# A change to a kernel

A Trainium2 kernel in raw Bass. Each change is traced through the code before it is run; then its result is given, and at the end why.

## The inputs

The reference program's inputs, by name, type and shape:

~~~text
x: float32 [16, 512, 256]
adj: int32 [16, 512, 512]
L0_gnn_Wq: float32 [256, 256]
L0_gnn_Wk: float32 [256, 256]
L0_gnn_Wv: float32 [256, 256]
L0_gnn_Wg: float32 [256, 512]
L0_gnn_bg: float32 [256]
L0_ffn_router_w: float32 [256, 8]
L0_ffn_Wg: float32 [8, 256, 512]
L0_ffn_Wu: float32 [8, 256, 512]
L0_ffn_Wd: float32 [8, 512, 256]
L0_ffn_Sg: float32 [256, 512]
L0_ffn_Su: float32 [256, 512]
L0_ffn_Sd: float32 [512, 256]
~~~

## The kernel

This version passes the check below. Parts that the changes do not touch are left out, as marked.

~~~python
from contextlib import ExitStack
import concourse.bass as bass
from concourse import mybir
P = 128
F32 = mybir.dt.float32
F32R = mybir.dt.float32r
BF16 = mybir.dt.bfloat16
I32 = mybir.dt.int32
U32 = mybir.dt.uint32
ALU = mybir.AluOpType
ACT = mybir.ActivationFunctionType
AX_X = mybir.AxisListType.X
LN_EPS = 1e-5
# ... lines 14 to 26 stand in the diff
    NT = N // P
    NH = 8
    DK = D // NH
    KF = D // P
    HPT = P // DK
    SCALE = float(DK) ** -0.5
# ... lines 33 to 43 stand in the diff
            return ctx.enter_context(nc.sbuf_tensor(name, shape, dt))
        def sem(name):
            return sems.enter_context(nc.semaphore(name))
        banks = [ctx.enter_context(nc.psum_tensor(f"bank{i}", [P, 512], F32)) for i in range(8)]
        S = banks[0:2]
        T = banks[2:4]
        C = banks[4:6]
        G = banks[6:8]
        xn = sb("xn", [P, NT, D])
        xp = sb("xp", [P, NT, D])
        xnp = sb("xnp", [P, NT, D])
        adj_i = sb("adj_i", [P, 2, N], I32)
        bias_q = [sb(f"bias_q{s}", [P, NT, N], BF16) for s in range(2)]
        xt_h = [sb(f"xt_h{s}", [P, KF, N], F32R) for s in range(2)]
        xt_l = [sb(f"xt_l{s}", [P, KF, N], F32R) for s in range(2)]
        QH, QL, KH, KL = range(4)
# ... lines 60 to 71 stand in the diff
        diff = sb("diff", [P, NT, D])
        x1 = sb("x1", [P, NT, D])
        W0, W1, WE, WT = D, D + 1, D + 2, D + 3
        wqkv_h = sb("wqkv_h", [P, KF, 3 * D], F32R)
        wqkv_l = sb("wqkv_l", [P, KF, 3 * D], F32R)
# ... lines 77 to 98 left out
        rstd = sb("rstd", [P, NT])
        rstd2 = sb("rstd2", [P, NT])
# ... lines 101 to 114 left out
        s_set = sem("s_set")
# ... lines 116 to 123 left out
        g_full = sem("g_full")
        g_hi = sem("g_hi")
        g_free = sem("g_free")
        s_ref = [sem(f"s_ref{h}") for h in range(NH)]
        s_full = sem("s_full")
        s_done = sem("s_done")
        p_exp = sem("p_exp")
        t_full = sem("t_full")
        t_free = sem("t_free")
# ... lines 133 to 138 stand in the diff
        s_rstd2 = sem("s_rstd2")
        s_xn2 = sem("s_xn2")
        s_st = sem("s_st")
        s_rt = sem("s_rt")
        s_el = sem("s_el")
# ... lines 144 to 146 left out
        s_held_pe, s_held_dve, s_held_pool, s_held_sp = (sem(f"s_held_{e}") for e in ("pe", "dve", "pool", "sp"))
# ... lines 148 to 167 left out
        UNITS = {p: name for name, p in sorted(UNIT_AT.items(), key=lambda x: x[1])}
# ... lines 169 to 171 left out
        def has(b, name, att, pre, post):
            kind = name[0]
            return late(b) if kind == "R" else post if kind in "CZXL" else pre
        def late(b):
            return b >= 2 if isinstance(b, int) else True
        def unit(b, name):
            return (b + 1) * NU + ORDER.index(name)
        def bank(par, name):
            return G[(par * NU + ORDER.index(name)) % 2]
        def hi_index(b, name):
            return (b + 1) * len(HI) + HI.index(name)
        def iterations(eng, body):
# ... lines 184 to 187 left out
            with eng.Fori(1, (NB - 2) // 2) as i:
                body(i * 2 + 1, 0, True, True, True)
                body(i * 2 + 2, 1, True, True, True)
            body(NB - 1, 0, True, False, True)
            body(NB, 1, False, False, True)
        def behind(b, p, lag, att):
            if p >= lag:
# ... lines 195 to 200 stand in the diff
        def _(sp):
            sp.dma_start(xn[:, :, :], x_t[0]).then_inc(s_x, 16)
            sp.dma_start(z[:, 0:3, :].rearrange("p i d -> p (i d)").rearrange("p (k n) -> p k n", k=1),
                         wqkv[0:P, :].rearrange("(k p) n -> p k n", p=P)).then_inc(s_w, 16)
            sp.dma_start(diff[:, 0:3, :].rearrange("p i d -> p (i d)").rearrange("p (k n) -> p k n", k=1),
                         wqkv[P:2 * P, :].rearrange("(k p) n -> p k n", p=P)).then_inc(s_w, 16)
            sp.dma_start(x1[:, :, :], wgate.rearrange("(k p) n -> p k n", p=P)).then_inc(s_w, 16)
            sp.dma_start(rw[:, :, :], router_w.rearrange("(k p) e -> p k e", p=P)).then_inc(s_w, 16)
            sp.dma_start(bgt[:, :], bg.rearrange("(o d) -> o d", o=1).to_broadcast([P, D])).then_inc(s_w, 16)
            def body(b, par, att, pre, post):
                B = b + 1
                A = b - 1
                if pre:
                    if not isinstance(B, int) or B > 0:
                        sp.wait_ge(g_full, unit(b - 1, "P1") + 1)
                        sp.wait_ge(s_xnst, B * 16)
                        sp.dma_start(xn[:, :, :], x_t[bass.ds(B, 1)].rearrange("o p i d -> p (o i) d")
# ... lines 218 to 221 left out
                if post:
                    sp.wait_ge(s_d, A * 2)
                    sp.wait_ge(s_xnst, A * 16 + 16)
                    dyn = not isinstance(A, int)
                    sp.dma_start(xp[:, :, :], x_t[bass.ds(A, 1)].rearrange("o p i d -> p (o i) d")
                                 if dyn else x_t[A]).then_inc(s_xp, 16)
# ... lines 228 to 239 stand in the diff
                    for r in {6: [0, 1, 2, 3], 7: [4, 5, 6, 7]}.get(h, []):
# ... lines 241 to 247 stand in the diff
                        for rows, (a, c) in enumerate([(QH, KH), (QL, KH), (QH, KL)]):
                            sp.dma_start(f32(stack[DK * rows:DK * rows + DK, r, :, :]),
                                         f32(qk[DK * j:DK * j + DK, m, a:c + 1:c - a, :])).then_inc(s_ref[r], 16)
                    dyn = not isinstance(A, int)
                    if h == 6 and post:
                        sp.wait_ge(s_mix, A * 2 + 2)
                        sp.dma_start(x1_t[bass.ds(A, 1)].rearrange("o p i d -> p (o i) d")
                                     if dyn else x1_t[A], x1[:, :, :]).then_inc(s_st, 16)
                    if h == 7 and post:
                        sp.wait_ge(g_free, unit(b, "X1") + 1)
# ... lines 258 to 261 left out
            sp.wait_ge(s_st, NB * 32)
        @block.tensor
        def _(pe):
            pe.wait_ge(s_const, 9)
            def split(out, lh, ll, rh, rl, first, last):
                pe.matmul(out, lh, rh, start=first, stop=False)
                pe.matmul(out, lh, rl, start=False, stop=False)
                return pe.matmul(out, ll, rh, start=False, stop=last)
            def turn(out, src, kf):
                for i in range(NT):
                    last = pe.transpose(out[:, P * i:P * i + P], src[:, i, P * kf:P * kf + P], ident[:, :])
                return last
            def do_unit(b, par, name):
                B, A = b + 1, b - 1
                o = bank(par, name)
                k = int(name[1])
                s = par
                if not (isinstance(b, int) and b == -1 and ORDER.index(name) == 0):
                    pe.wait_ge(g_free, unit(b, name) - 1)
                if name[0] == "P":
                    pe.wait_ge(s_xn, B * NT + NT)
# ... lines 283 to 289 stand in the diff
                        last = split(o[:, :], wqkv_h[:, kf, c0:c0 + P], wqkv_l[:, kf, c0:c0 + P],
                                     xt_h[s][:, kf, :], xt_l[s][:, kf, :], kf == 0, kf == KF - 1)
                elif name[0] == "V":
                    for ii in range(2):
                        i = 2 * k + ii
                        for kf in range(KF):
                            last = split(o[:, D * ii:D * ii + D], xt_h[s][:, kf, P * i:P * i + P],
# ... lines 297 to 304 stand in the diff
                    pe.matmul(o[:, 0:D], ones2[0:2, :], bg2[0:2, :], start=True, stop=False)
                    for kf in range(KF):
                        split(o[:, 0:D], xt_h[s][:, kf, tok], xt_l[s][:, kf, tok],
                              wg_h[:, KF + kf, :], wg_l[:, KF + kf, :], False, False)
                    for kf in range(KF):
                        last = split(o[:, 0:D], ct_h[:, kf, tok], ct_l[:, kf, tok],
                                     wg_h[:, kf, :], wg_l[:, kf, :], False, kf == KF - 1)
                elif name[0] == "X":
                    pe.wait_ge(s_xn2, A * NT + NT)
                    last = turn(o, xn2, k)
                elif name[0] == "L":
                    pe.wait_ge(g_free, unit(b, "X1") + 1)
                    zt = z[:, :, :].rearrange("p i d -> p (i d)")
                    for i in range(NT):
                        for kf in range(KF):
                            last = pe.matmul(o[:, E * i:E * i + E], zt[:, N * kf + P * i:N * kf + P * i + P],
                                             rw[:, kf, :], start=kf == 0, stop=kf == KF - 1)
                elif name[0] == "R":
                    pe.wait_ge(s_rt, (b - 2) * RT + RT_MB)
                    for i in range(NT):
# ... lines 325 to 327 left out
                        last = pe.matmul(o[:, E * i:E * i + E], ones_b[:, :], msum[:, :], start=False, stop=True)
                last.then_inc(g_full, 1)
            def body(b, par, att, pre, post):
                here = 1 - par
                for h in range(NH):
                    for t in range(NT):
# ... lines 334 to 344 stand in the diff
                            n = eb * POS + ep
                            pe.wait_ge(p_exp, n + 1)
                            if not isinstance(eb, int) or eb > 0 or ep >= 2:
                                pe.wait_ge(t_free, n - 1)
                            for kt in range(NT):
                                last = pe.transpose(T[ep % 2][:, P * kt:P * kt + P],
                                                    pf[ep % RING][:, P * kt:P * kt + P], ident[:, :])
                            last.then_inc(t_full, 1)
                        if p in UNITS:
                            name = UNITS[p]
                            if has(b, name, att, pre, post):
                                do_unit(b, par, name)
                            else:
# ... lines 358 to 375 stand in the diff
        def _(act):
            act.wait_ge(s_w, 80)
            zf = z[:, :, :].rearrange("p i d -> p (i d)")
            df = diff[:, :, :].rearrange("p i d -> p (i d)")
            act.activation(wqkv_h[:, 0, :], zf[:, 0:3 * D], ACT.Copy).then_inc(s_set, 1)
            act.activation(wqkv_h[:, 1, :], df[:, 0:3 * D], ACT.Copy).then_inc(s_set, 1)
            act.activation(wg_h[:, :, :], x1[:, :, :], ACT.Copy).then_inc(s_set, 1)
            def evacuate(b, par, name):
                B, A = b + 1, b - 1
                o = bank(par, name)
                k = int(name[1])
                act.wait_ge(g_full, unit(b, name) + 1)
                if name[0] in "VZXL":
                    act.wait_ge(g_free, unit(b, name))
                if name[0] == "P":
                    act.activation(xt_h[par][:, k, :], o[:, :], ACT.Copy).then_inc(g_hi, 1)
                elif name[0] in "QK":
                    if name == "Q0":
                        for h in range(NH):
                            act.wait_ge(s_ref[h], B * 48)
# ... lines 396 to 403 stand in the diff
                    act.activation(z[:, k, :], o[:, 0:D], ACT.Tanh, scale=0.5).then_inc(g_free, 1)
                elif name[0] == "C":
                    act.activation(ct_h[:, k, :], o[:, :], ACT.Copy).then_inc(g_hi, 1)
                elif name[0] == "X":
                    act.wait_ge(s_mix, A * 2 + 1)
                    act.activation(zf[:, N * k:N * k + N], o[:, :], ACT.Copy).then_inc(g_free, 1)
                elif name[0] == "L":
                    act.wait_ge(s_rt, A * RT)
                    act.activation(lg[:, :, :], o[:, 0:NT * E].rearrange("p (i e) -> p i e", e=E),
                                   ACT.Copy).then_inc(g_free, 1)
            def second_choice(A):
                act.wait_ge(s_rt, A * RT + RT_DL)
                act.activation(el[:, :], dl[:, :], ACT.Exp).then_inc(s_el, 1)
            def att_before(b):
                return not isinstance(b, int) or b >= 1
            def body(b, par, att, pre, post):
                A = b - 1
                for h in range(NH):
                    for t in range(NT):
                        p = h * NT + t
                        if p - 1 in UNITS:
# ... lines 425 to 427 left out
                            elif has(b, name, att, pre, post):
                                evacuate(b, par, name)
                            else:
                                act.wait_ge(g_full, unit(b, name) + 1)
                                if name in HI:
                                    act.wait_ge(g_hi, hi_index(b, name))
                                else:
                                    act.wait_ge(g_free, unit(b, name))
                                act.nop().then_inc(g_hi if name in HI else g_free, 1)
                        eb, ep, was = behind(b, p, EVAC, att)
# ... lines 438 to 453 stand in the diff
            second_choice(NB - 1)
        @block.vector
        def _(dve):
            zf = z[:, :, :].rearrange("p i d -> p (i d)")
# ... lines 458 to 466 stand in the diff
                dve.tensor_copy(iota_e[:, :], iota_i[:, :]).then_inc(s_rt0, 1)
# ... lines 468 to 474 stand in the diff
                dve.tensor_tensor(bg2[:, :], bgt[:, :], f32(bgh[:, :]), ALU.subtract).then_inc(s_lo, 1)
                dve.wait_ge(s_lo, 4)
                dve.tensor_copy(bg2[0:1, :], bgh[0:1, :]).then_inc(s_lo, 1)
                dve.wait_ge(s_lo, 5)
                dve.wait_ge(s_rt0, 4)
                dve.nop().then_inc(s_set, 2)
            def low(b, par, name):
                B, A = b + 1, b - 1
                o = bank(par, name)
# ... lines 484 to 486 left out
                else:
                    dve.wait_ge(g_full, unit(b, name) + 1)
                dve.wait_ge(g_free, unit(b, name))
                if name[0] == "P":
                    dve.tensor_tensor(xt_l[par][:, k, :], o[:, :], f32(xt_h[par][:, k, :]), ALU.subtract).then_inc(g_free, 1)
                elif name[0] in "QK":
                    hi, lo = (QH, QL) if name[0] == "Q" else (KH, KL)
                    dve.tensor_tensor(qk[:, k, lo, :], o[:, :], f32(qk[:, k, hi, :]), ALU.subtract).then_inc(g_free, 1)
                elif name[0] == "C":
                    dve.tensor_tensor(ct_l[:, k, :], o[:, :], f32(ct_h[:, k, :]), ALU.subtract).then_inc(g_free, 1)
                elif name[0] == "R":
                    dve.tensor_tensor(posb[:, :, :], o[:, 0:NT * E].rearrange("p (i e) -> p i e", e=E),
                                      start_e[:, :].rearrange("p (o e) -> p o e", o=1).to_broadcast([P, NT, E]),
                                      ALU.add).then_inc(g_free, 1)
            def skip(b, name):
                if name in HI:
                    dve.wait_ge(g_hi, hi_index(b, name) + 1)
                else:
                    dve.wait_ge(g_full, unit(b, name) + 1)
                dve.wait_ge(g_free, unit(b, name))
                dve.nop().then_inc(g_free, 1)
# ... lines 508 to 510 left out
                    dve.bn_stats(st[:, i, :], src[:, i, :]).then_inc(s, 1)
            def variance(st, m, va, s, base):
                dve.wait_ge(s, base + NT)
                dve.nop().then_inc(s_held_dve, 1)
                for i in range(NT):
# ... lines 516 to 536 stand in the diff
                    dve.max(mx8[:, i, :], lg[:, i, :]).then_inc(s_rt, 1)
                dve.wait_ge(s_rt, rt + RT_MAX)
                dve.nop().then_inc(s_held_dve, 1)
                for i in range(NT):
                    dve.max_index(ix8[:, i, :], mx8[:, i, :], lg[:, i, :]).then_inc(s_rt, 1)
                dve.wait_ge(s_rt, rt + RT_IX)
                dve.tensor_copy(ef[:, :, :], ix8[:, :, 0:2]).then_inc(s_rt, 1)
            def mark(A):
# ... lines 545 to 547 left out
                dve.tensor_tensor(oh, ef[:, :, :].rearrange("p i (k o) -> p (i k) o", o=1)
                                  .to_broadcast([P, 2 * NT, E]),
                                  iota_e[:, :].rearrange("p (o e) -> p o e", o=1)
                                  .to_broadcast([P, 2 * NT, E]), ALU.is_equal).then_inc(s_rt, 1)
# ... lines 552 to 558 left out
            def weigh(A):
                rt = A * RT
                wv = xn2[:, :, W0:W1 + 1]
# ... lines 562 to 565 left out
                dve.reciprocal(wv[:, :, 0], ea[:, :]).then_inc(s_rt, 1)
                dve.wait_ge(s_rt, rt + RT_W0)
                dve.tensor_copy(xn2[:, :, WE], ef[:, :, 0]).then_inc(s_rt, 1)
                dve.tensor_scalar(xn2[:, :, WT], xn2[:, :, WT], float(N), None, ALU.add).then_inc(s_rt, 1)
                dve.tensor_tensor(wv[:, :, 1], el[:, :], wv[:, :, 0], ALU.mult).then_inc(s_rt, 1)
            def place(b, par):
                rt = (b - 2) * RT
                dve.wait_ge(g_full, unit(b, "R0") + 1)
                low(b, par, "R0")
                dve.tensor_tensor(msum[:, :], msum[:, :], msd[:, :], ALU.add).then_inc(s_rt, 1)
                dve.wait_ge(g_free, unit(b, "R0") + 1)
                oh = onehot[:, :, :].rearrange("p (i k) e -> p i k e", k=2)
                dve.tensor_tensor(pick[:, :, :, :], oh, posb[:, :, :].rearrange("p i (o e) -> p i o e", o=1)
                                  .to_broadcast([P, NT, 2, E]), ALU.mult).then_inc(s_rt, 1)
# ... lines 580 to 585 left out
            def body(b, par, att, pre, post):
                B, A = b + 1, b - 1
                for h in range(NH):
                    for t in range(NT):
                        p = h * NT + t
# ... lines 591 to 603 stand in the diff
                            name = UNITS[p - 2]
                            if name[0] in "PQKC" and has(b, name, att, pre, post):
# ... lines 606 to 614 stand in the diff
                        if pre and p == DVE_AT["var"]:
                            dve.wait_ge(s_xn, B * NT)
                            variance(stats, mv, vr, s_stat, B * (2 * NT + 1))
                        if isinstance(b, int) and b == -1 and p == UNIT_AT["P1"] + 2:
                            prepare()
                        if pre and p in (DVE_AT["bias0"], DVE_AT["bias1"]):
                            k = 0 if p == DVE_AT["bias0"] else 1
                            dve.wait_ge(s_adj, B * 32 + 16 * k + 16)
                            if not isinstance(b, int) or b >= 1:
                                dve.wait_ge(s_done, b * POS)
                            dve.tensor_scalar(bias_q[par][:, 2 * k:2 * k + 2, :], adj_i[:, :, :], 0.0, MASKED,
                                              ALU.is_equal, ALU.mult).then_inc(s_bias, 1)
                        if post and p == DVE_AT["gate"]:
                            dve.wait_ge(g_free, unit(b, "Z3") + 1)
                            dve.wait_ge(s_d, A * 2 + 2)
                            dve.scalar_tensor_tensor(out=df[:, :], in0=zf[:, :], scalar=1.0, in1=df[:, :],
                                                     op0=ALU.add, op1=ALU.mult).then_inc(s_mix, 1)
                        if post and p == DVE_AT["x1"]:
                            dve.wait_ge(s_mix, A * 2 + 1)
                            x1f = x1[:, :, :].rearrange("p i d -> p (i d)")
                            dve.scalar_tensor_tensor(out=x1f, in0=df[:, :], scalar=0.5, in1=x1f,
                                                     op0=ALU.mult, op1=ALU.add).then_inc(s_mix, 1)
                        if post and p == DVE_AT["stat2"]:
                            dve.wait_ge(s_mix, A * 2 + 2)
                            statistics(x1, stats2, s_stat2, A * (2 * NT + 1))
# ... lines 640 to 647 stand in the diff
                            weigh(b - 2)
# ... lines 649 to 654 stand in the diff
        @block.gpsimd
        def _(pool):
            for m in (ident, ident_b):
                pool.memset(m[:, :], 0.0).then_inc(s_const, 1)
            pool.memset(below[:, :], 1.0).then_inc(s_const, 1)
# ... lines 660 to 662 left out
            for m in (ident, ident_b):
# ... lines 664 to 670 left out
            def scatter(A, j):
                if j == 0:
                    pool.wait_ge(s_rt, A * RT + RT_IDX)
                    pool.nop().then_inc(s_held_pool, 1)
                i, k = j // 2, j % 2
                pool.indirect_dma_start(
                    out=xg_dram, out_offset=bass.IndirectOffsetOnAxis(ap=idx[:, i, k:k + 1], axis=0),
                    in_=xn2[:, i, :], in_offset=None).then_inc(s_scat, 16)
            def body(b, par, att, pre, post):
                B, A = b + 1, b - 1
                for p in range(POS):
                    if p in SCATTER_AT and (b >= 2 if isinstance(b, int) else True):
                        scatter(b - 2, SCATTER_AT[p])
                    if pre and p == POOL_AT["rstd"]:
                        pool.wait_ge(s_stat, B * (2 * NT + 1) + 2 * NT + 1)
                        pool.wait_ge(s_xn, B * NT)
                        pool.tensor_tensor(rstd[:, :], vr[:, :], mhalf[:, :], ALU.pow).then_inc(s_rstd, 1)
                    if pre and p == POOL_AT["xn"]:
                        pool.wait_ge(s_rstd, B + 1)
                        pool.nop().then_inc(s_held_pool, 1)
                        for i in range(NT):
# ... lines 692 to 707 stand in the diff
                        pool.tensor_tensor(rstd2[:, :], vr2[:, :], mhalf[:, :], ALU.pow).then_inc(s_rstd2, 1)
                    if post and p == POOL_AT["xn2"]:
                        pool.wait_ge(s_rstd2, A + 1)
                        pool.wait_ge(s_scat, A * 16 * 2 * NT)
                        pool.nop().then_inc(s_held_pool, 1)
                        for i in range(NT):
                            pool.tensor_scalar(xn2[:, i, 0:D], x1[:, i, :], mv2[:, i, 0:1], rstd2[:, i:i + 1],
                                               ALU.subtract, ALU.mult).then_inc(s_xn2, 1)
            iterations(pool, body)
def ffn_phase(nc, sems, w_dram, xt2_dram, x1_dram, xg_dram, out, ident, msum, xn2, idx, s_scat, nb, region,
              experts, inter):
    D = out.shape[1]
# ... lines 720 to 722 left out
    NT = BLOCK // P
# ... lines 724 to 735 left out
    with ctx:
        def sb(name, shape, dt=F32):
            return ctx.enter_context(nc.sbuf_tensor(name, shape, dt))
        def sem(name):
            return sems.enter_context(nc.semaphore(name))
        banks = [ctx.enter_context(nc.psum_tensor(f"fbank{i}", [P, 512], F32)) for i in range(8)]
        GB, UB, TB, OB = banks[0:2], banks[2:4], banks[4:6], banks[6:8]
# ... lines 743 to 806 left out
        g_full = sem("g_fullb")
# ... lines 808 to 814 left out
        s_held_dve, s_held_pool, s_held_sp = (sem(f"f_held_{e}") for e in ("dve", "pool", "sp"))
# ... lines 816 to 840 left out
        def _(pool):
# ... lines 842 to 853 left out
            for j in range(2 * NT):
                pool.indirect_dma_start(
                    out=xg_dram, out_offset=bass.IndirectOffsetOnAxis(ap=idx[:, j // 2, j % 2:j % 2 + 1], axis=0),
                    in_=xn2[:, j // 2, :], in_offset=None).then_inc(s_scat, 16)
# ... lines 858 to 863 left out
            def add(n, s, first):
# ... lines 865 to 872 left out
                pool.nop().then_inc(s_held_pool, 1)
# ... lines 874 to 887 left out
        def _(sp):
# ... lines 889 to 914 left out
            def body(n, s, shared, before, after):
# ... lines 916 to 925 left out
                if after is not None:
# ... lines 927 to 930 left out
                    sp.nop().then_inc(s_held_sp, 1)
                    if after:
                        load_shared(n + 1, 1 - s)
                    else:
# ... lines 935 to 938 left out
                        if not before:
                            sp.wait_ge(s_tk, (n - SH) * TK)
                            sp.nop().then_inc(s_held_sp, 1)
# ... lines 942 to 958 left out
        def _(pe):
            def turn(n, s):
                pe.wait_ge(s_xb[s], (n - s) * 8 + 16)
                for k in range(KF):
                    if not isinstance(n, int) or n > SH:
                        pe.wait_ge(x_lo, n * 2 + k - 1)
                    for i in range(NT):
                        last = pe.transpose(TB[k][:, P * i:P * i + P], xb[s][:, i, P * k:P * k + P], ident[:, :])
                    last.then_inc(x_full, 1)
            def split(out_, lh, ll, rh, rl, first, last):
                pe.matmul(out_, lh, rh, start=first, stop=False)
                pe.matmul(out_, lh, rl, start=False, stop=False)
                return pe.matmul(out_, ll, rh, start=False, stop=last)
            def gate_up(n, s, m, shared):
# ... lines 973 to 976 left out
                for w, (bank, free, full) in enumerate([(GB, s_sg, g_full), (UB, s_am, u_full)]):
# ... lines 978 to 981 left out
                    for k in range(KF):
                        c = CH * w + inter * k + P * m
                        last = split(bank[m % 2][:, :], wh[ws][:, c:c + P], wl[ws][:, c:c + P],
                                     xh[s][:, k, :], xl[s][:, k, :], k == 0, k == KF - 1)
                    last.then_inc(full, 1)
            def down(n, s, shared):
# ... lines 988 to 990 left out
                for j in range(2):
# ... lines 992 to 995 left out
                    for ii in range(2):
                        i = 2 * j + ii
                        for m in range(MT):
                            c = 2 * CH + D * m
                            last = split(OB[j][:, D * ii:D * ii + D], ah[s][:, m, P * i:P * i + P],
                                         al[s][:, m, P * i:P * i + P], wh[ws][:, c:c + D], wl[ws][:, c:c + D],
                                         m == 0, m == MT - 1)
                    last.then_inc(y_full, 1)
            pe.wait_ge(s_ones, 1)
            pe.matmul(OB[0][:, 0:experts], fones[:, :], msum[:, :], start=True, stop=True).then_inc(s_cnt, 1)
            def body(n, s, shared, before, after):
                gate_up(n, s, 0, shared)
                gate_up(n, s, 1, shared)
                if after is False:
                    turn(n + 1, 1 - s)
# ... lines 1011 to 1017 left out
        def _(act):
            def high(n, s, shared):
# ... lines 1020 to 1023 left out
                for k in range(KF):
                    if not shared:
                        act.wait_ge(x_full, (n - SH) * 2 + k + 1)
                    act.activation(xh[s][:, k, :], flat(s)[:, BLOCK * k:BLOCK * k + BLOCK] if shared else TB[k][:, :],
                                   ACT.Copy).then_inc(x_hi, 1)
            def out_(n, s, first):
# ... lines 1030 to 1034 left out
                for j in range(2):
                    act.wait_ge(y_full, n * 2 + j + 1)
                    for ii in range(2):
                        i = 2 * j + ii
                        last = act.activation(yb[s][:, i, :], OB[j][:, D * ii:D * ii + D], ACT.Copy,
                                              scale=wt[s][:, i:i + 1])
                    last.then_inc(s_y[j], 1)
            def silu(n, s, m):
                k0 = n * MT + m
                act.wait_ge(g_full, k0 + 1)
# ... lines 1045 to 1048 left out
                act.activation(ah[s][:, m, :], am[m % 2][:, :], ACT.Copy).then_inc(s_ah, 1)
# ... lines 1050 to 1062 left out
        def _(dve):
# ... lines 1064 to 1068 left out
            def over(a, shape, pattern):
                return a.rearrange(pattern, o=1).to_broadcast(shape)
# ... lines 1071 to 1086 left out
            def mul(n, s, m):
# ... lines 1088 to 1092 left out
                dve.tensor_tensor(am[m % 2][:, :], sg[m % 2][:, :], UB[m % 2][:, :], ALU.mult).then_inc(s_am, 1)
# ... lines 1094 to 1103 left out
            def take(n, s):
# ... lines 1105 to 1111 left out
                dve.nop().then_inc(s_held_dve, 1)
# ... lines 1113 to 1116 left out
                dve.scalar_tensor_tensor(out=wa[:, :], in0=xb[s][:, :, WE], scalar=own[:, 0:1], in1=xb[s][:, :, W0],
                                         op0=ALU.is_equal, op1=ALU.mult).then_inc(s_tk, 1)
                dve.scalar_tensor_tensor(out=wb[:, :], in0=xb[s][:, :, WE], scalar=own[:, 0:1], in1=xb[s][:, :, W1],
                                         op0=ALU.not_equal, op1=ALU.mult).then_inc(s_tk, 1)
                dve.wait_ge(s_tk, t0 + 4)
                dve.tensor_tensor(wt[s][:, :], wa[:, :], wb[:, :], ALU.add).then_inc(s_tk, 1)
            def count_blocks():
# ... lines 1124 to 1132 left out
                dve.tensor_scalar(est[:, :], ef[:, :], float(region), None, ALU.mult).then_inc(s_k, 1)
                dve.tensor_scalar(jr[:, :], jf[:, :], float(BLOCK), None, ALU.mult).then_inc(s_k, 1)
# ... lines 1135 to 1140 left out
                chain(dve.tensor_tensor_scan(cum[:, :], ones_e[:, :], nblk[:, :], 0.0, ALU.mult, ALU.add))
                chain(dve.tensor_tensor(base[:, :], cum[:, :], nblk[:, :], ALU.subtract))
                chain(dve.scalar_tensor_tensor(out=shift[:, :], in0=base[:, :], scalar=float(BLOCK), in1=est[:, :],
                                               op0=ALU.mult, op1=ALU.subtract))
# ... lines 1145 to 1154 left out
            def tables():
                dve.tensor_tensor(tstart[:, :], cnt[:, :], est[:, :], ALU.add).then_inc(s_k, 1)
                dve.tensor_scalar(trf[:, :], ge1[:, :, experts - 1], float(UNUSED), None, ALU.mult).then_inc(s_k, 1)
                chain(dve.tensor_tensor(rows[:, :, :], rows[:, :, :], ge0[:, :, :], ALU.mult))
                dve.tensor_tensor(ge1[:, :, :], ge0[:, :, :], over(ef[:, :], [P, NR, experts], "p (o e) -> p o e"),
                                  ALU.mult).then_inc(s_k, 1)
# ... lines 1161 to 1201 left out
def program(nc, x, adj, wqkv, wgate, bg, router_w, w_all, out):
# ... lines 1203 to 1212 left out
    with ExitStack() as ctx:
        def sb(name, shape, dt=F32):
            return ctx.enter_context(nc.sbuf_tensor(name, shape, dt))
        ident = sb("ident", [P, P])
        msum = sb("msum", [P, experts], BF16)
        xn2 = sb("xn2", [P, n // P, XW])
        idx = sb("idx", [P, n // P, 2], U32)
        s_scat = ctx.enter_context(nc.semaphore("s_scat"))
        attention_phase(nc, ctx, x, adj, wqkv, wgate, bg, router_w, xn_dram, x1_dram, xt2_dram, xg_dram,
                        ident, msum, xn2, idx, s_scat, region)
        ffn_phase(nc, ctx, w_all, xt2_dram, x1_dram, xg_dram, out, ident, msum, xn2, idx, s_scat, nb, region,
                  experts, inter)
def kernel(x, adj, L0_gnn_Wq, L0_gnn_Wk, L0_gnn_Wv, L0_gnn_Wg, L0_gnn_bg, L0_ffn_router_w,
# ... lines 1226 to 1233 left out
    arrays = {
        "x": np.asarray(x),
        "adj": np.asarray(adj),
        "wqkv": np.concatenate([np.asarray(w).T for w in (L0_gnn_Wq, L0_gnn_Wk, L0_gnn_Wv)], axis=1),
        "wgate": np.asarray(L0_gnn_Wg).T,
# ... lines 1239 to 1254 left out
~~~

## The check

Each version is built for the chip and then run in the instruction-level simulator with its race detector on. The run must end, and the outputs must be finite and agree with the reference within bounds. A version can fail by a data race, a semaphore race, a deadlock, NaN or inf, wrong values, a read of memory that it has not written, or a refusal by the build. The simulator fills memory that was never written with NaN and refuses most reads of bytes that still belong to an earlier tile.

## Change 1, to the kernel above

~~~diff
--- before.py
+++ after.py
@@ -14,13 +14,13 @@
 MASKED = -1e30
 BLOCK = 512
 XW = 256 + 4
-UNIT_AT = {"R0": 1, "C0": 6, "C1": 7, "Z0": 10, "Z1": 11, "Z2": 12, "Z3": 13, "P0": 14, "P1": 15, "Q0": 18,
-           "K0": 19, "Q1": 20, "K1": 21, "V0": 22, "V1": 23, "X0": 24, "X1": 25, "L0": 28}
-ACT_AT = {"exp": 0}
-DVE_AT = {"mark": 0, "weigh": 2, "place": 3, "stat": 4, "var": 5, "bias0": 8, "gate": 15, "x1": 16,
-          "stat2": 17, "var2": 18, "bias1": 20, "choose": 30}
-POOL_AT = {"rstd": 6, "xn": 7, "diff": 9, "x1": 11, "rstd2": 19, "xn2": 20}
-SCATTER_AT = {3: 0, 4: 1, 5: 2, 10: 3, 12: 4, 13: 5, 14: 6, 15: 7}
+UNIT_AT = {"R0": 4, "C0": 9, "C1": 10, "Z0": 13, "Z1": 14, "Z2": 15, "Z3": 16, "P0": 17, "P1": 18, "Q0": 20,
+           "K0": 21, "Q1": 22, "K1": 23, "V0": 24, "V1": 25, "X0": 28, "X1": 29, "L0": 31}
+ACT_AT = {"exp": 3}
+DVE_AT = {"choose": 1, "mark": 2, "weigh": 4, "place": 6, "stat": 9, "var": 10, "bias0": 12, "gate": 18, "x1": 19,
+          "stat2": 20, "var2": 21, "bias1": 26}
+POOL_AT = {"rstd": 11, "xn": 12, "diff": 9, "x1": 14, "rstd2": 22, "xn2": 23}
+SCATTER_AT = {7: 0, 8: 1, 15: 2, 16: 3, 17: 4, 18: 5, 19: 6, 20: 7}
 def attention_phase(nc, sems, x, adj, wqkv, wgate, bg, router_w, xn_dram, x1_dram, xt2_dram, xg_dram,
                     ident, msum, xn2, idx, s_scat, region):
     NB, N, D = x.shape
@@ -33,11 +33,13 @@
     E = router_w.shape[1]
     TURN = 2
     EVAC = 2
-    PV = 4
-    NORM = 2 * NT
+    PV = 10
+    BACK = 22
     RING = 4
+    GRP = 4
+    TB_ = 2 * GRP
+    HALF = 2 * P
     POS = NH * NT
-    VW = DK + 2
     ctx = ExitStack()
     with ctx:
         def sb(name, shape, dt=F32):
@@ -60,12 +62,14 @@
         qk = sb("qk", [P, KF, 4, N], F32R)
         stack = sb("stack", [P, NH, 2, N], F32R)
         SR = 3 * DK
-        v = [sb(f"v{s}", [P, NT, NH, VW]) for s in range(2)]
+        v = [sb(f"v{s}", [P, NT, NH, DK]) for s in range(2)]
         pf = [sb(f"pf{i}", [P, N]) for i in range(RING)]
-        pt = [sb(f"pt{i}", [P, NT, P]) for i in range(RING)]
+        pt = [sb(f"pt{i}", [P, GRP, NT, HALF]) for i in range(2)]
+        ct = [sb(f"ct{i}", [P, N]) for i in range(2)]
         nmax = sb("nmax", [P, RING])
-        rden = sb("rden", [P, NH, NT])
-        c_tok = [sb(f"c_tok{s}", [P, NT, D]) for s in range(2)]
+        den = sb("den", [P, 2, NT, GRP])
+        rden = sb("rden", [P, 2, NT, GRP])
+        c_tok = sb("c_tok", [P, NT, D])
         ct_h = sb("ct_h", [P, KF, N], F32R)
         ct_l = sb("ct_l", [P, KF, N], F32R)
         z = sb("z", [P, NT, D])
@@ -133,6 +137,8 @@
         pv = sem("pv")
         s_norm = sem("s_norm")
         s_den = sem("s_den")
+        s_ct = sem("s_ct")
+        b_full = sem("b_full")
         s_d = sem("s_d")
         s_mix = sem("s_mix")
         s_stat2 = sem("s_stat2")
@@ -195,6 +201,8 @@
                 return b, p - lag, att
             before = att if not isinstance(b, int) else 0 < b <= NB
             return b - 1, p - lag + POS, before
+        def tile_of(p):
+            return p // 16, p // 8 % 2, p % GRP, 2 * (p // 8 % 2) + p % 8 // GRP
         def f32(t):
             return t.bitcast(F32)
         @block.sync
@@ -228,12 +236,12 @@
                     sp.dma_start(xnp[:, :, :], xn_t[bass.ds(A, 1)].rearrange("o p i d -> p (o i) d")
                                  if dyn else xn_t[A]).then_inc(s_xp, 16)
                 for h in range(NH):
-                    if h == 2 and pre:
+                    if h == 4 and pre:
                         sp.wait_ge(s_xn, B * NT + NT)
                         sp.dma_start(xn_t[B] if isinstance(B, int) else
                                      xn_t[bass.ds(B, 1)].rearrange("o p i d -> p (o i) d"),
                                      xn[:, :, :]).then_inc(s_xnst, 16)
-                    if h == 3 and pre:
+                    if h == 4 and pre:
                         sp.wait_ge(s_bias, B * 2 + 1)
                         sp.dma_start(adj_i[:, :, :], (adj_t[B] if isinstance(B, int) else
                                      adj_t[bass.ds(B, 1)].rearrange("o p i n -> p (o i) n"))[:, 2:4]).then_inc(s_adj, 16)
@@ -241,7 +249,7 @@
                         if not pre:
                             continue
                         if att:
-                            sp.wait_ge(s_full, b * POS + r * NT + NT)
+                            sp.wait_ge(s_full, b * POS + 16 * (r // GRP) + 12 + r % GRP + 1)
                             sp.nop().then_inc(s_held_sp, 1)
                         m, j = r // HPT, r % HPT
                         sp.wait_ge(g_free, unit(b, "K0" if m == 0 else "K1") + 1)
@@ -283,7 +291,7 @@
                     last = turn(o, xn, k)
                 elif name[0] in "QK":
                     if isinstance(b, int) and b == -1:
-                        pe.wait_ge(s_set, 15)
+                        pe.wait_ge(s_set, 7)
                     pe.wait_ge(g_free, unit(b, "P1") + 1)
                     c0 = (D if name[0] == "K" else 0) + P * k
                     for kf in range(KF):
@@ -297,8 +305,8 @@
                                          xt_l[s][:, kf, P * i:P * i + P], wqkv_h[:, kf, 2 * D:],
                                          wqkv_l[:, kf, 2 * D:], kf == 0, kf == KF - 1)
                 elif name[0] == "C":
-                    pe.wait_ge(s_norm, A * NH + NH)
-                    last = turn(o, c_tok[s], k)
+                    pe.wait_ge(s_norm, A * 2 + 2)
+                    last = turn(o, c_tok, k)
                 elif name[0] == "Z":
                     pe.wait_ge(g_free, unit(b, "C1") + 1)
                     tok = slice(P * k, P * k + P)
@@ -334,11 +342,13 @@
                         p = h * NT + t
                         if att:
                             n = b * POS + p
-                            if t == 0:
-                                pe.wait_ge(s_ref[h], b * 48 + 48)
+                            g, r, j, tq = tile_of(p)
+                            hd = GRP * g + j
+                            if tq == 0:
+                                pe.wait_ge(s_ref[hd], b * 48 + 48)
                             if not isinstance(b, int) or b > 0 or p >= 2:
                                 pe.wait_ge(s_done, n - 1)
-                            pe.matmul(S[p % 2][:, :], stack[0:SR, h, 0, P * t:P * t + P], stack[0:SR, h, 1, :],
+                            pe.matmul(S[p % 2][:, :], stack[0:SR, hd, 0, P * tq:P * tq + P], stack[0:SR, hd, 1, :],
                                       start=True, stop=True).then_inc(s_full, 1)
                         eb, ep, was = behind(b, p, TURN, att)
                         if was:
@@ -358,18 +368,28 @@
                                 pe.wait_ge(g_full, unit(b, name))
                                 pe.nop().then_inc(g_full, 1)
                         eb, ep, was = behind(b, p, PV, att)
-                        if was:
-                            eh, et = ep // NT, ep % NT
+                        if was and ep % TB_ < NT:
+                            g, r, kt = ep // 16, ep // TB_ % 2, ep % TB_
                             vs = v[here if ep <= p else par]
-                            if ep == 0:
-                                pe.wait_ge(g_free, unit(eb - 1, "V1") + 1)
-                            if et == 0 and not (isinstance(eb, int) and eb == 0 and eh < 2):
-                                pe.wait_ge(s_norm, eb * NH + eh - 1)
-                            pe.wait_ge(t_free, eb * POS + ep + 1)
-                            for kt in range(NT):
-                                last = pe.matmul(C[eh % 2][:, VW * et:VW * et + DK + 1], pt[ep % RING][:, kt, :],
-                                                 vs[:, kt, eh, 0:DK + 1], start=kt == 0, stop=kt == NT - 1)
-                            last.then_inc(pv, 1)
+                            if kt == 0:
+                                if ep == 0:
+                                    pe.wait_ge(g_free, unit(eb - 1, "V1") + 1)
+                                if r == 0 and (not isinstance(eb, int) or eb > 0):
+                                    pe.wait_ge(s_norm, eb * 2 + g - 1)
+                                pe.wait_ge(t_free, eb * POS + ep + TB_)
+                            for j in range(GRP):
+                                last = pe.matmul(C[g][DK * j:DK * j + DK, HALF * r:HALF * r + HALF],
+                                                 vs[:, kt, GRP * g + j, :], pt[r][:, j, kt, :],
+                                                 start=kt == 0, stop=kt == NT - 1)
+                            if kt == NT - 1:
+                                last.then_inc(pv, 1)
+                        eb, ep, was = behind(b, p, BACK + 1, att)
+                        if was and ep % 16 == 0:
+                            g = ep // 16
+                            pe.wait_ge(s_ct, eb * 2 + g + 1)
+                            for i in range(NT):
+                                last = pe.transpose(C[g][:, P * i:P * i + P], ct[g][:, P * i:P * i + P], ident[:, :])
+                            last.then_inc(b_full, 1)
             iterations(pe, body)
             do_unit(NB + 1, NB % 2, "R0")
         @block.scalar
@@ -396,8 +416,8 @@
                     act.activation(qk[:, k, QH if name[0] == "Q" else KH, :], o[:, :], ACT.Copy).then_inc(g_hi, 1)
                 elif name[0] == "V":
                     if att_before(b):
-                        act.wait_ge(pv, b * POS)
-                    act.activation(v[par][:, 2 * k:2 * k + 2, :, 0:DK].rearrange("p i h d -> p (i h) d"),
+                        act.wait_ge(pv, b * 4)
+                    act.activation(v[par][:, 2 * k:2 * k + 2, :, :].rearrange("p i h d -> p (i h) d"),
                                    o[:, :].rearrange("p (j d) -> p j d", d=DK), ACT.Copy).then_inc(g_free, 1)
                 elif name[0] == "Z":
                     act.wait_ge(s_st, A * 32)
@@ -438,16 +458,28 @@
                         if was:
                             n = eb * POS + ep
                             act.wait_ge(t_full, n + 1)
-                            if not isinstance(eb, int) or eb > 0 or ep >= RING:
-                                act.wait_ge(pv, n + 1 - RING)
-                            act.activation(pt[ep % RING][:, :, :], T[ep % 2][:, :].rearrange("p (k q) -> p k q", q=P),
+                            if ep % TB_ == 0 and (not isinstance(eb, int) or eb > 0 or ep >= 16):
+                                act.wait_ge(pv, eb * 4 + ep // TB_ - 1)
+                            g, r, j, tq = tile_of(ep)
+                            act.activation(pt[r][:, j, :, P * (tq % 2):P * (tq % 2) + P],
+                                           T[ep % 2][:, :].rearrange("p (k q) -> p k q", q=P),
                                            ACT.Copy).then_inc(t_free, 1)
                         if att:
                             n = b * POS + p
-                            r = p % RING
+                            i = p % RING
+                            g, r, j, tq = tile_of(p)
+                            if p % 16 == 0 and (not isinstance(b, int) or b > 0):
+                                act.wait_ge(s_norm, b * 2 + g - 1)
                             act.wait_ge(s_done, n + 1)
-                            act.activation(pf[r][:, :], pf[r][:, :], ACT.Exp, bias=nmax[:, r:r + 1],
-                                           scale=-1.0).then_inc(p_exp, 1)
+                            act.activation(pf[i][:, :], pf[i][:, :], ACT.Exp, bias=nmax[:, i:i + 1], scale=-1.0,
+                                           accum_out=den[:, g, tq, j:j + 1]).then_inc(p_exp, 1)
+                        eb, ep, was = behind(b, p, BACK, att)
+                        if was and ep % 16 == 0:
+                            g = ep // 16
+                            act.wait_ge(pv, eb * 4 + 2 * g + 2)
+                            if not isinstance(eb, int) or eb > 0:
+                                act.wait_ge(b_full, eb * 2 + g - 1)
+                            act.activation(ct[g][:, :], C[g][:, :], ACT.Copy).then_inc(s_ct, 1)
                         if p == ACT_AT["exp"] and late(b):
                             second_choice(b - 2)
             iterations(act, body)
@@ -458,9 +490,6 @@
             df = diff[:, :, :].rearrange("p i d -> p (i d)")
             dve.memset(f32(ones2[:, :]), 1.0).then_inc(s_set, 1)
             def prepare():
-                for s in range(2):
-                    for i in range(NT):
-                        dve.memset(v[s][:, i, :, DK:DK + 2], 1.0).then_inc(s_set, 1)
                 dve.memset(msum[:, :], 0.0).then_inc(s_rt0, 1)
                 dve.wait_ge(s_const, 9)
                 dve.tensor_scalar(xn2[:, :, WT], tok_i[:, :], -float(N), None, ALU.add).then_inc(s_rt0, 1)
@@ -468,7 +497,7 @@
                 dve.wait_ge(s_rt0, 3)
                 dve.tensor_scalar(start_e[:, :], iota_e[:, :], float(region), None, ALU.mult).then_inc(s_rt0, 1)
                 dve.tensor_copy(bgh[:, :], bgt[:, :]).then_inc(s_set, 1)
-                dve.wait_ge(s_set, 13)
+                dve.wait_ge(s_set, 5)
                 dve.tensor_tensor(wqkv_l[:, 0, :], zf[:, 0:3 * D], f32(wqkv_h[:, 0, :]), ALU.subtract).then_inc(s_lo, 1)
                 dve.tensor_tensor(wqkv_l[:, 1, :], df[:, 0:3 * D], f32(wqkv_h[:, 1, :]), ALU.subtract).then_inc(s_lo, 1)
                 dve.tensor_tensor(wg_l[:, :, :], x1[:, :, :], f32(wg_h[:, :, :]), ALU.subtract).then_inc(s_lo, 1)
@@ -516,21 +545,23 @@
                     dve.bn_aggr(m[:, i, :], st[:, i, :]).then_inc(s, 1)
                 dve.wait_ge(s, base + 2 * NT)
                 dve.tensor_scalar(va[:, :], m[:, :, 1], LN_EPS, None, ALU.add).then_inc(s, 1)
-            def normalise(b, h, s):
-                dve.wait_ge(pv, b * POS + h * NT + NT)
-                if h == 0 and (not isinstance(b, int) or b >= 2):
-                    dve.wait_ge(s_d, b * 2 - 2)
+            def normalise(b, g):
+                dve.wait_ge(b_full, b * 2 + g + 1)
+                dve.wait_ge(p_exp, b * POS + 16 * g + 16)
+                if g == 0 and (not isinstance(b, int) or b >= 1):
+                    dve.wait_ge(s_d, b * 2)
                     dve.nop().then_inc(s_held_dve, 1)
-                    dve.wait_ge(g_full, unit(b - 1, "C1") + 1)
-                o = C[h % 2][:, 0:NT * VW].rearrange("p (i w) -> p i w", w=VW)
-                dve.reciprocal(rden[:, h, :], o[:, :, DK]).then_inc(s_den, 1)
-                dve.wait_ge(s_den, b * NH + h + 1)
-                dve.tensor_tensor(c_tok[s][:, :, DK * h:DK * h + DK], o[:, :, 0:DK],
-                                  rden[:, h, :].rearrange("p (i o) -> p i o", o=1).to_broadcast([P, NT, DK]),
-                                  ALU.mult).then_inc(s_norm, 1)
-            def choose(b, A):
+                    dve.wait_ge(g_full, unit(b, "C1") + 1)
+                    dve.nop().then_inc(s_held_dve, 1)
+                dve.reciprocal(rden[:, g, :, :], den[:, g, :, :]).then_inc(s_den, 1)
+                dve.wait_ge(s_den, b * 2 + g + 1)
+                dve.tensor_tensor(c_tok[:, :, P * g:P * g + P].rearrange("p i (j d) -> p i j d", d=DK),
+                                  C[g][:, :].rearrange("p (i j d) -> p i j d", j=GRP, d=DK),
+                                  rden[:, g, :, :].rearrange("p i (j o) -> p i j o", o=1)
+                                  .to_broadcast([P, NT, GRP, DK]), ALU.mult).then_inc(s_norm, 1)
+            def choose(A):
                 rt = A * RT
-                dve.wait_ge(g_free, unit(b, "L0") + 1)
+                dve.wait_ge(g_free, unit(A + 1, "L0") + 1)
                 dve.wait_ge(s_rt, rt)
                 dve.nop().then_inc(s_held_dve, 1)
                 for i in range(NT):
@@ -591,13 +622,14 @@
                         if att:
                             n = b * POS + p
                             r = p % RING
+                            tq = tile_of(p)[3]
                             dve.wait_ge(s_full, n + 1)
                             if p == 0:
                                 dve.wait_ge(s_bias, b * 2 + 2)
                             if not isinstance(b, int) or b > 0 or p >= RING:
                                 dve.wait_ge(t_full, n + 1 - RING)
                             dve.nop().then_inc(s_held_dve, 1)
-                            dve.tensor_tensor_reduce(pf[r][:, :], S[p % 2][:, :], bias_q[1 - par][:, t, :], -SCALE,
+                            dve.tensor_tensor_reduce(pf[r][:, :], S[p % 2][:, :], bias_q[1 - par][:, tq, :], -SCALE,
                                                      -3.0 * MASKED, ALU.add, ALU.min,
                                                      nmax[:, r:r + 1]).then_inc(s_done, 1)
                         if p - 2 in UNITS:
@@ -606,9 +638,9 @@
                                 low(b, par, name)
                             elif name[0] in "PQKC" or (name == "R0" and not late(b)):
                                 skip(b, name)
-                        eb, ep, was = behind(b, p, NORM, att)
-                        if was and t == 0:
-                            normalise(eb, ep // NT, 1 - par if ep <= p else par)
+                        eb, ep, was = behind(b, p, BACK + 2, att)
+                        if was and ep % 16 == 0:
+                            normalise(eb, ep // 16)
                         if pre and p == DVE_AT["stat"]:
                             dve.wait_ge(s_x, B * 16 + 16)
                             statistics(xn, stats, s_stat, B * (2 * NT + 1))
@@ -640,8 +672,8 @@
                         if post and p == DVE_AT["var2"]:
                             dve.wait_ge(s_xn2, A * NT)
                             variance(stats2, mv2, vr2, s_stat2, A * (2 * NT + 1))
-                        if post and p == DVE_AT["choose"]:
-                            choose(b, A)
+                        if late(b) and p == DVE_AT["choose"]:
+                            choose(b - 2)
                         if late(b) and p == DVE_AT["mark"]:
                             mark(b - 2)
                         if late(b) and p == DVE_AT["weigh"]:
@@ -649,6 +681,7 @@
                         if late(b) and p == DVE_AT["place"]:
                             place(b, par)
             iterations(dve, body)
+            choose(NB - 1)
             mark(NB - 1)
             weigh(NB - 1)
             place(NB + 1, NB % 2)
@@ -692,16 +725,16 @@
                             pool.tensor_scalar(xn[:, i, :], xn[:, i, :], mv[:, i, 0:1], rstd[:, i:i + 1],
                                                ALU.subtract, ALU.mult).then_inc(s_xn, 1)
                     if post and p in (POOL_AT["diff"], POOL_AT["x1"]):
-                        pool.wait_ge(s_norm, A * NH + NH)
+                        pool.wait_ge(s_norm, A * 2 + 2)
                         pool.wait_ge(s_xp, A * 32 + 32)
                         if p == POOL_AT["diff"]:
                             pool.wait_ge(s_mix, A * 2)
-                            pool.tensor_tensor(diff[:, :, :], xnp[:, :, :], c_tok[par][:, :, :],
+                            pool.tensor_tensor(diff[:, :, :], xnp[:, :, :], c_tok[:, :, :],
                                                ALU.subtract).then_inc(s_d, 1)
                         else:
                             pool.wait_ge(s_st, A * 32)
                             pool.wait_ge(s_xn2, A * NT)
-                            pool.tensor_tensor(x1[:, :, :], xp[:, :, :], c_tok[par][:, :, :],
+                            pool.tensor_tensor(x1[:, :, :], xp[:, :, :], c_tok[:, :, :],
                                                ALU.add).then_inc(s_d, 1)
                     if post and p == POOL_AT["rstd2"]:
                         pool.wait_ge(s_stat2, A * (2 * NT + 1) + 2 * NT + 1)
~~~

### Trace

1. Hunks in order.
 - Schedule tables: every unit moves, with L0 from 28 to 31; `choose` goes from 30 to 1, and scatters, pool and ACT positions move.
 - Constants: PV 10, BACK 22, GRP 4, TB_ 8, HALF 256; VW and NORM go.
 - Buffers: `v` loses its ones columns, `pt` becomes two slots, `ct` and `den` are new, `rden` is reshaped and `c_tok` goes from two slots to one.
 - Semaphores `s_ct` and `b_full` are new, as is `tile_of`.
 - SP: the xn store and second adj load move to h == 4; the `s_full` target for stack reloads changes.
 - PE: `s_set` 15 becomes 7; C reads `c_tok`; scores use `hd`, `tq`; PV is transposed into `C[g]`, with a back-transpose added.
 - ACT: `pv` targets, `pt` slots, `accum_out=den`, a copy to `ct`.
 - DVE: memsets removed, `normalise(b, g)`, `choose(A)`, `tq` for the bias, a tail `choose`.
 - Pool: `s_norm` targets and `c_tok`.

2. Sizes. The code needs NT = 4 (Z0..Z3, the two bias halves, `tile_of` giving tq 0..3). NH = 8, so POS = 32 and every body runs p = 0..31.

3. `tile_of`. p = 0 gives g 0, r 0, j 0, tq 0. p = 7 gives j 3, tq 1. p = 12 gives r 1, j 0, tq 3. p = 31 gives g 1, r 1, j 3, tq 3. All 32 (head, tq) pairs appear once. The last use of head r is at 16*(r//4) + 12 + r%4, so the SP target, one more than that, covers the last read of `stack[r]`. That closes.

4. `s_set`. ACT makes 3 increments, `ones2` one, `bgh` one: 5 before `dve.wait_ge(s_set, 5)`. The later `dve.nop().then_inc(s_set, 2)` makes 7, which matches `pe.wait_ge(s_set, 7)`. The removed eight memsets account exactly for 15 to 7 and 13 to 5. The columns they set are no longer read, since PV takes `vs[:, kt, GRP * g + j, :]` with width DK. `den` is written by `accum_out` before `reciprocal`, under `p_exp >= b*32 + 16*g + 16`.

5. PV and `pt`. Batch 0 (ep 0..7) has its four kt matmul sets at ep 0..3, so p 10..13. The first waits `t_free >= 8`; ep 7 is transposed at p 9, before it in PE order. ACT refills slot 0 at ep 16 (p 18) after `pv >= 1`, produced at p 13. Batch 3 waits `pv >= 2`, produced at ep 11, p 21; ACT asks for it at ep 24, p 26. This is ordered without a cycle.

6. Does sharing bank `C[g]` between heads break accumulation? Heads j write partitions 32j..32j+31, one quadrant each. The Trainium skill states that a starting matmul clears the bits of its bank over the quadrants written only. Within one quadrant the r = 1 group starts after r = 0 has finished its kt = 3, so no open sum is cleared.

7. Back-transpose. `ct[g]` is copied at p 22 after `pv >= 2`, transposed at p 23 after `s_ct`, normalised at p 24 after `b_full`. Group 1 lands at p 38, 39, 40, so p 6, 7, 8 of the next body. C0 at 9 and pool `diff` at 9 follow. The next PV into `C[g]` waits `s_norm >= eb*2 + g - 1`, the preceding block's group g. These counts hold.

8. Now the moved units. Each unit makes one `g_full` and one `g_free`. ACT handles its part under `if p - 1 in UNITS:`, and DVE its part under `if p - 2 in UNITS:`, except R0's real part, which DVE does in `place`. P1 at 18: ACT at 19, DVE at 20. X1 at 29: ACT at 30. L0 at 31: ACT would need p = 32. Does any p reach it?

9. ACT's `body` has p = h*NT + t with a maximum of 31, so p - 1 is at most 30. Position 31 is never matched. At p = 0 the key is -1, which is no unit position. The unprinted lines 425 to 427 lie inside this `if`, so they cannot run for L0. After `iterations(act, body)` only `second_choice(NB - 1)` follows. Formerly L0 at 28 was met at p = 29.

10. Could another engine free L0? DVE's branch needs p = 33, and it covers only `"PQKC"` and R0 anyway. In `evacuate` the `name[0] == "L"` copy into `lg` carries the only L0 `g_free`; the skip path's `act.nop()` sits under the same `p - 1` test. Nothing frees L0.

11. Counting from body -1, with 18 units and R0 at index 0, L0 at 17. L has `post` false, so PE does its nop and `g_full` reaches 18. `g_free` has 17 increments, from units 0 to 16. In body 0, R0 is unit 18; `late(0)` is false, so PE issues a nop and `g_full` reaches 19. At p = 6 DVE runs `skip(0, "R0")`: `dve.wait_ge(g_full, 19)` passes, then `dve.wait_ge(g_free, 18)` sees 17.

12. Can the missing increment come later from someone past that point? C0's ACT skip adds only `g_hi` if it is in HI, and its `g_free` comes from DVE, which is blocked. Z0's ACT skip waits `g_free >= unit(0, "Z0")`, above 17. PE at P0 waits `g_free` too. No increment is reachable; DVE stops, then scores stop at `s_done` and `t_full`, and SP and Pool behind them.

13. Does something fail before that? In body 0 up to p 5 attention uses `S`, `pf`, `nmax` and `den`: exp waits `s_done`, and the first transposes wait `p_exp`. Nothing unordered appears. On build rules, PV output starts at 0, 32, 64 or 96 and is 256 columns of one bank. `pt` grows from 8 to 32 KiB per partition, but the total cannot be formed with declarations left out; the printed large tensors come to roughly 180 KiB against about 208 KiB usable.

14. Weighing. The grouped attention path is consistent in its counts and banks. The L0 move to the last position drops its evacuation in every body, and the first consequence is a certain wait on `g_free` in body 0, on any schedule. The forecast is a deadlock.

Verdict before the run: it deadlocks (chance of passing: 4 in 100).

### Result

The version deadlocked.

~~~text
DeadlockException: Deadlock detected!
simulate(): machine quiescent with 15 timeline(s) still parked — deadlock:
  Core 0: DVE waits for ACT, ACT waits for DVE.
  The program has branches, so an instruction said to be still to come may never run.
  Core 0: DVE is stuck at I-5729 (EventSemaphore, just before kernel.py:632): g_free (Sem114) is 17 and must be >= 18. ACT I-4201 (EventSemaphore, just before kernel.py:464) would add 1, but comes 15 instructions after I-4168, where ACT is stuck; 119 more instructions would add to it.
  Core 0: ACT is stuck at I-4168 (Activation, kernel.py:474): s_done (Sem124) is 7 and must be >= 8. DVE I-11249 (ISA, kernel.py:632) would add 1, but comes 3 instructions after I-572
~~~

## Trying a fix

Steps 8 to 11 already found it: `"L0": 31` has no ACT turn under `if p - 1 in UNITS:`. DVE's `g_free is 17 and must be >= 18` is the R0 skip of step 11; ACT's `s_done` 7 against 8 follows from it. Position 30 restores that turn.

~~~diff
--- before.py
+++ after.py
@@ -16,5 +16,5 @@
 XW = 256 + 4
 UNIT_AT = {"R0": 4, "C0": 9, "C1": 10, "Z0": 13, "Z1": 14, "Z2": 15, "Z3": 16, "P0": 17, "P1": 18, "Q0": 20,
-           "K0": 21, "Q1": 22, "K1": 23, "V0": 24, "V1": 25, "X0": 28, "X1": 29, "L0": 31}
+           "K0": 21, "Q1": 22, "K1": 23, "V0": 24, "V1": 25, "X0": 28, "X1": 29, "L0": 30}
 ACT_AT = {"exp": 3}
 DVE_AT = {"choose": 1, "mark": 2, "weigh": 4, "place": 6, "stat": 9, "var": 10, "bias0": 12, "gate": 18, "x1": 19,
~~~

L0 at 30 meets ACT at p = 31, so every body makes its 18 `g_free` increments. PE at 30 waits for X1, which ACT frees at the start of p = 30, before anything that needs a later PE step. The last DVE unit is K1, met at 25. Sizes do not change. The risk is a second fault in the new grouped attention, which ran only up to position 7 so far. Chance of passing: 83 in 100.

The patched version passed the check.

The run confirms the patch: moving L0 alone cures the deadlock, and the grouped attention passes with it; the patched version was not run on a chip. It adds no wait and gives up one position of L0's move. No other printed unit lies past its engine's lag. In the forecast, "ran only up to position 7" is false for PE: `pe.wait_ge(s_done, n - 1)` lets score 8 through at 7, and PE stops at position 9.

## Why change 1 failed

The deciding rule comes from the code: an increment under a test that never holds does not exist. Here both the real copy in `evacuate` and the skip `act.nop()` stand inside that one test, so real and skipped bodies lose it alike. Before the change L0 stood at 28 and was met at 29, inside the loop; no printed line checks the table against the lag. A chip would hang too, because the same semaphore wait can never be met.

The trace in hindsight. Steps 8 to 11 decided it. Step 12 is false in "scores stop at `s_done` and `t_full`": besides `s_ref`, the score matmul waits on `s_done` alone. Score 9 wants 8 and sees 7, and ACT is parked on `s_done` as well. R0 as index 0 and 18 units per body rested on the left-out `ORDER`; the message agrees with them. The pass of the patched version settles, for the simulator and the build, the open space total of step 13 and the grouped attention path of steps 3 to 7.

To carry over. When a hand-made schedule moves a unit, add each engine's lag to the new position and check that the sum stays within the loop, or that the next body picks it up. Check this for the skip paths as well, since they carry increments too.
